# A change to a kernel

A Trainium2 kernel in raw Bass. Each change is traced through the code before it is run; then its result is given, and at the end why.

## The inputs

From the reference program:

~~~python
kernel_name = 'mk_decoder_preln_d2_seqx_r8_e20e03'
~~~

The reference program's inputs, by name, type and shape:

~~~text
x: float32 [64, 128, 128]
ctx_1024: float32 [64, 120, 128]
fside_BxS2_0: float32 [64, 120]
L0_attn_Wq: float32 [128, 128]
L0_attn_Wk: float32 [128, 128]
L0_attn_Wv: float32 [128, 128]
L0_attn_Wp: float32 [128, 128]
L0_attn_bp: float32 [128]
L0_xattn_Wq: float32 [128, 128]
L0_xattn_bq: float32 [128]
L0_xattn_Wk: float32 [128, 128]
L0_xattn_bk: float32 [128]
L0_xattn_Wv: float32 [128, 128]
L0_xattn_bv: float32 [128]
L0_xattn_Wo: float32 [128, 128]
L0_xattn_bo: float32 [128]
L0_ffn_Wm: float32 [128, 128]
L0_ffn_bm: float32 [128]
L0_ffn_expert_emb: float32 [16, 16]
L0_ffn_W1: float32 [16, 16, 64]
L0_ffn_b1: float32 [16, 64]
L0_ffn_W2: float32 [16, 64, 16]
L0_ffn_b2: float32 [16, 16]
L0_ffn_Wo: float32 [128, 128]
L0_ffn_bo: float32 [128]
L1_attn_wq: float32 [128, 128]
L1_attn_bq: float32 [128]
L1_attn_wk: float32 [128, 128]
L1_attn_bk: float32 [128]
L1_attn_wv: float32 [128, 128]
L1_attn_bv: float32 [128]
L1_attn_wo: float32 [128, 128]
L1_attn_bo: float32 [128]
L1_attn_rot_cos: float32 [512, 4]
L1_attn_rot_sin: float32 [512, 4]
L1_xattn_in_proj_weight: float32 [384, 128]
L1_xattn_in_proj_bias: float32 [384]
L1_xattn_out_proj_weight: float32 [128, 128]
L1_xattn_out_proj_bias: float32 [128]
L1_ffn_norm_scale: float32 [128]
L1_ffn_w_router: float32 [8, 128]
L1_ffn_w_up: float32 [8, 512, 128]
L1_ffn_w_down: float32 [8, 128, 256]
~~~

## The kernel

This version passes the check below. Parts that the changes do not touch are left out, as marked.

~~~python
import math
from contextlib import ExitStack
import concourse.bass as bass
from concourse import mybir
F32, F32R = mybir.dt.float32, mybir.dt.float32r
ACT = mybir.ActivationFunctionType
ALU = mybir.AluOpType
AX = mybir.AxisListType
BATCH, SEQ, EMB, CTX = 64, 128, 128, 120
HEADS, HD = 16, 8
G = 2
class Step:
# ... lines 13 to 24 left out
def need(eng, sem, value):
    if not isinstance(value, int) or value > 0:
        eng.wait_ge(sem, value)
class Semaphores:
# ... lines 29 to 31 left out
    def __call__(self, name):
        self.made.append(self.nc.alloc_semaphore(f"{self.tag}_{name}"))
# ... lines 34 to 41 left out
def attention_phase(nc, kind, tag, x_sb, const, stacks, dram):
    cross = kind in ("cross", "weighted")
    linear, scrambled, weighted = kind == "linear", kind == "scrambled", kind == "weighted"
# ... lines 45 to 59 left out
    ctx = ExitStack()
    with ctx:
        def sb(name, shape, dt=F32):
            return ctx.enter_context(nc.sbuf_tensor(f"{tag}_{name}", shape, dt))
        sem = Semaphores(nc, ctx, tag)
        def sem2(name):
            return [sem(f"{name}{r}") for r in range(2)]
        wq, wk, wv = sb("wq", [128, EMB]), sb("wk", [128, EMB]), sb("wv", [128, EMB])
# ... lines 68 to 80 left out
        if scrambled:
            vT, v_stack = sb("vT", [128, 2, qn]), sb("v_stack", [32, 4 * qn])
            k_placed, q_placed, v_placed = sb("k_placed", [128, 2, 4 * qn], F32R), sb("q_placed", [32, 2, 4 * qn], F32R), sb("v_placed", [32, 2, 4 * qn])
            rot, raw, raw_b = sb("rot", [128, 2, 4]), sb("raw", [128, 2, EMB]), sb("raw_b", [1, 2, EMB])
            rope_tmp, rot_b = sb("rope_tmp", [128, 2, 4, 16]), sb("rot_b", [1, 2, EMB])
            query_f, query_r, max_spread = sb("query_f", [128, 16], F32R), sb("query_r", [128, 8]), sb("max_spread", [128, 16 * G, 8], F32R)
# ... lines 87 to 93 left out
        weights_in, stats_done, mv_done = sem("weights_in"), sem("stats_done"), sem("mv_done")
# ... lines 95 to 109 left out
        if scrambled:
            max_spread_done, queries_made = sem("max_spread_done"), sem("queries_made")
# ... lines 112 to 114 left out
            rope_in, rope_mul, rope_add, rope_done = sem("rope_in"), sem("rope_mul"), sem("rope_add"), sem("rope_done")
# ... lines 116 to 141 left out
        n_weights = 8 if not linear else 5
        def pass_waits(eng):
            eng.sem_inc(passed[eng.engine], 1)
        with nc.Block() as block:
            @block.sync
            def _(sp):
# ... lines 148 to 152 left out
                if scrambled:
                    sp.dma_start(raw_b[:, 0, :], dram["bq"]).then_inc(weights_in, 16)
                    sp.dma_start(raw_b[:, 1, :], dram["bk"]).then_inc(weights_in, 16)
                    sp.dma_start(bv[:, 0:1], dram["bv"]).then_inc(weights_in, 16)
                    sp.dma_start(rot[:, 0, :], dram["cos"].broadcast_to([128, 4])).then_inc(rope_in, 16)
                    sp.dma_start(rot[:, 1, :], dram["sin"].broadcast_to([128, 4])).then_inc(rope_in, 16)
                    sp.wait_ge(rope_done, 1)
                    sp.dma_start(bq[:], rot_b[0:1, 0, :]).then_inc(rope_in, 16)
                    sp.dma_start(bk[:], rot_b[0:1, 1, :]).then_inc(rope_in, 16)
                elif not linear:
                    sp.dma_start(bq[:], dram["bq"]).then_inc(weights_in, 16)
                    sp.dma_start(bk[:], dram["bk"]).then_inc(weights_in, 16)
                    sp.dma_start(bv[:], dram["bv"].broadcast_to([128, EMB])).then_inc(weights_in, 16)
# ... lines 166 to 220 left out
            def _(pool):
                pool.wait_ge(weights_in, 16 * n_weights)
                def step(t):
# ... lines 224 to 227 left out
                    pool.tensor_tensor(x_sb[:, t.ds(G), :], x_sb[:, t.ds(G), :],
                                       bo[:].unsqueeze(1).broadcast_to([128, G, EMB]), ALU.add).then_inc(x_biased, 1)
# ... lines 230 to 254 left out
                    if not scrambled:
# ... lines 256 to 258 left out
                        if weighted:
                            a = const["abundance"][:keys, t.ds(G)].unsqueeze(2)
                            pool.tensor_tensor(v_sb[:keys, r], v_raw[:keys, r], a.broadcast_to([keys, G, EMB]), ALU.mult)
                            pool.tensor_tensor(den_w[:keys, r], const["ones"][:keys, 0:32].unsqueeze(1).broadcast_to([keys, G, 32]),
                                               a.broadcast_to([keys, G, 32]), ALU.mult).then_inc(v_ready, 1)
                        else:
                            pool.tensor_copy(v_sb[:keys, r], v_raw[:keys, r]).then_inc(v_ready, 1)
                run_steps(pool, step)
# ... lines 267 to 275 stand in the diff
                    act.wait_ge(logvar_done, s.count(1, 1))
                    need(act, xn_done, s.count(1, -1))
                    act.activation(rstd[:, s.ring, :], logvar[:, s.ring, :], ACT.Exp, scale=-0.5).then_inc(rstd_done, 1)
                def recip_of(s, b):
                    act.wait_ge(values_mm, s.count(8, 4 * b + 4))
                    need(act, recip_ready, s.count(2, b - 1))
                    act.activation(logden[:, b, :], den_ps[:], ACT.Ln, bias=const["eps_den" if linear else "zero"][:]).then_inc(logden_ready, 1)
# ... lines 283 to 285 left out
                def features(t):
                    for w, mm in enumerate((q_mm, k_mm)):
                        src = misc[(pos["q"] + w) % 2][:, 0:qn]
                        act.wait_ge(mm, t.count(1, 1))
                        need(act, feat_done, t.back(2).count(2, w + 1))
                        act.activation(feat[:, t.ring, w, 0, :], src, ACT.Exp)
                        act.activation(feat[:, t.ring, w, 1, :], src, ACT.Relu).then_inc(feat_act, 1)
                def high_parts(t):
                    r = t.ring
                    for w, (mm, hi, parts, bias, n) in enumerate(((q_mm, qhi_ready, q_parts, bq, qn), (k_mm, khi_ready, k_parts, bk, kn))):
                        src = misc[(pos["q"] + w) % 2][:, 0:n]
                        if linear:
                            act.wait_ge(feat_done, t.count(2, w + 1))
                            src = feat[:, r, w, 2, :]
# ... lines 300 to 305 left out
                        if scrambled:
# ... lines 307 to 309 left out
                        act.activation(parts[:, r, 0, :], src, ACT.Identity, bias=const["zero"][:] if linear else bias[:]).then_inc(hi, 1)
# ... lines 311 to 314 left out
                def group_q(t):
                    act.wait_ge(q_in[t.ring], t.half(16 * 4, 1))
# ... lines 317 to 322 stand in the diff
                    if live(t):
                        if cross:
# ... lines 325 to 330 left out
                        if scrambled:
# ... lines 332 to 336 left out
                    for slot in range(SLOTS):
# ... lines 338 to 354 left out
                        if slot == 9 and scrambled and live(t):
                            group_q(t)
# ... lines 357 to 385 stand in the diff
                    for b in range(G):
# ... lines 387 to 392 left out
                def normalise(s):
# ... lines 394 to 396 left out
                    for b in range(G):
                        last = dve.tensor_scalar(xn[:, s.ring, b, :], row_block(s, b), mv[:, s.ring, b, 0:1], rstd[:, s.ring, b:b + 1],
                                                 ALU.subtract, ALU.mult)
                    last.then_inc(xn_done, 1)
                def add_y(s, b):
                    dve.wait_ge(y_mm, s.count(2, b + 1))
                    dve.wait_ge(x_biased, s.count(1, 1))
                    dve.tensor_tensor(row_block(s, b), misc[pos[f"y{b}"] % 2][:, 0:EMB], row_block(s, b), ALU.add).then_inc(y_added, 1)
                def attend(s, b):
                    dve.wait_ge(recip_ready, s.count(2, b + 1))
                    need(dve, y_mm, s.count(2, b - 1))
                    def view(tile, order):
                        return tile.rearrange(f"p (j {order}) -> p j f r", j=4, f=16) if scrambled else tile
# ... lines 410 to 415 stand in the diff
                        need(dve, qlo_ready if w == 0 else klo_ready, t.count(1, -1))
                        dve.scalar_tensor_tensor(out=feat[:, t.ring, w, 2, :], in0=feat[:, t.ring, w, 0, :], scalar=1.0, in1=feat[:, t.ring, w, 1, :],
                                                 op0=ALU.min, op1=ALU.add).then_inc(feat_done, 1)
                def low_parts(t):
                    r = t.ring
                    for w, (hi, lo, parts, bias, n) in enumerate(((qhi_ready, qlo_ready, q_parts, bq, qn), (khi_ready, klo_ready, k_parts, bk, kn))):
                        dve.wait_ge(hi, t.count(1, 1))
                        if linear:
                            dve.tensor_tensor(parts[:, r, 1, :], feat[:, r, w, 2, :], parts[:, r, 0, :], ALU.subtract).then_inc(lo, 1)
                        else:
                            dve.scalar_tensor_tensor(out=parts[:, r, 1, :], in0=misc[(pos["q"] + w) % 2][:, 0:n], scalar=bias[:],
                                                     in1=parts[:, r, 0, :], op0=ALU.add, op1=ALU.subtract).then_inc(lo, 1)
                def take_values(t):
# ... lines 429 to 431 left out
                    if scrambled:
                        need(dve, v_in[r], t.half(16 * 4))
                        dve.tensor_scalar(vT[:, r, :], bank[:, 0:qn], bv[:, 0:1], None, ALU.add).then_inc(vT_ready, 1)
                    else:
                        src = bank[:keys, 0:G * EMB].rearrange("p (b e) -> p b e", b=G)
                        need(dve, v_ready, t.count(1, -1))
                        if linear:
                            dve.tensor_copy(v_raw[:keys, r], src).then_inc(vraw_ready, 1)
                        else:
                            dve.tensor_tensor(v_raw[:keys, r], src, bv[:keys].unsqueeze(1).broadcast_to([keys, G, EMB]), ALU.add).then_inc(vraw_ready, 1)
# ... lines 442 to 454 left out
                def maximum(B, n):
# ... lines 456 to 459 left out
                    dve.tensor_reduce(out=negmax[:, B.ring, :].rearrange("p (j q) -> p j q", j=4)[:, :, g * G + b],
                                      in_=score_ps[n % 2][:, 0:4 * keys].rearrange("p (j k) -> p j k", j=4),
                                      axis=AX.X, op=ALU.max, negate=True).then_inc(max_done, 1)
                def spread_maxima(B):
                    dve.wait_ge(max_done, B.count(8, 8))
                    dve.wait_ge(queries_made, 2)
                    need(dve, maxT_mm, B.count(1, 0))
                    dve.tensor_tensor(max_spread[:], negmax[:, B.ring, :].unsqueeze(2).broadcast_to([128, 16 * G, 8]),
                                      query_r[:].unsqueeze(1).broadcast_to([128, 16 * G, 8]), ALU.mult).then_inc(max_spread_done, 1)
                def mask(C, n):
                    dve.wait_ge(scoresT_mm, C.count(8, n + 1))
                    need(dve, values_mm, C.count(8, n - 7))
                    dve.tensor_tensor(probs[:, n, :].rearrange("p (j c) -> p j c", j=4), scoreT_ps[n % 2][:].rearrange("p (j c) -> p j c", j=4),
                                      const["causal"][:].unsqueeze(1).broadcast_to([128, 4, SEQ]), ALU.mult).then_inc(probs_ready, 1)
# ... lines 474 to 509 left out
            def _(pe):
                pe.wait_ge(weights_in, 16 * n_weights)
                if scrambled:
                    pe.wait_ge(rope_done, 1)
                rows = 96 if linear else 97
# ... lines 515 to 657 left out
class ExpertPhase:
    def __init__(self, nc, ctx, tag):
        self.nc, self.ctx, self.tag, self.steps_n = nc, ctx, tag, BATCH // GF
        self.sem = Semaphores(nc, ctx, tag)
    def sb(self, name, shape, dt=F32):
        return self.ctx.enter_context(self.nc.sbuf_tensor(f"{self.tag}_{name}", shape, dt))
# ... lines 664 to 674 left out
def experts_phase(nc, x_sb, const, ins):
    NH, NE, D, I = 8, 16, 16, 64
    with ExitStack() as ctx:
        ph = ExpertPhase(nc, ctx, "f0")
        sb, sem, live = ph.sb, ph.sem, ph.live
        wm, bm = sb("wm", [128, EMB]), sb("bm", [128, 1])
        emb = sb("emb", [128, NH * NE])
        w1_raw, w1_hi, w1 = sb("w1_raw", [96, NE * I]), sb("w1_hi", [96, NE * I], F32R), sb("w1", [96, NE * I], F32R)
        w2, b2 = sb("w2", [128, NE // 2, 32]), sb("b2", [128, 2])
        wo, bo = sb("wo", [128, EMB]), sb("bo", [128, EMB])
        spread = sb("spread", [128, 16, 128], F32R)
# ... lines 686 to 703 left out
        stack_free = sem("stack_free")
        stats_seen, loaded, zeroed, w1_split, prepared = sem("stats_seen"), sem("loaded"), sem("zeroed"), sem("w1_split"), sem("prepared")
        stats_done, mv_done, logvar_done, rstd_done, xn_done, x_biased = (sem(n) for n in (
            "stats_done", "mv_done", "logvar_done", "rstd_done", "xn_done", "x_biased"))
        xnT_mm, lnT_ready, h_mm, hT_ready, hhi_ready, hlo_ready = (sem(n) for n in (
            "xnT_mm", "lnT_ready", "h_mm", "hT_ready", "hhi_ready", "hlo_ready"))
        stacked = [sem(f"stacked{r}") for r in range(2)]
        logits_mm, shifted_ready, expd_ready, route_seq, first_ready, sum_ready = (sem(n) for n in (
            "logits_mm", "shifted_ready", "expd_ready", "route_seq", "first_ready", "sum_ready"))
        second_ready, pool_seq, chosen_ready, wT_mm, whi_ready, wT_ready = (sem(n) for n in (
            "second_ready", "pool_seq", "chosen_ready", "wT_mm", "whi_ready", "wT_ready"))
        hid_mm, act_ready, exp_mm, spread_mm, spread_ready, prod_ready, comb_mm, comb_ready, y_mm, y_added = (sem(n) for n in (
            "hid_mm", "act_ready", "exp_mm", "spread_mm", "spread_ready", "prod_ready", "comb_mm", "comb_ready", "y_mm", "y_added"))
        sums_done = sem("sums_done")
# ... lines 718 to 728 left out
        with nc.Block() as block:
            @block.sync
            def _(sp):
                for dst, name in ((wm, "wm"), (bm, "bm"), (emb, "emb"), (w2, "w2"), (b2, "b2"), (wo, "wo"), (gather, "gather")):
                    sp.dma_start(dst[:], ins[f"f0_{name}"]).then_inc(loaded, 16)
                sp.dma_start(bo[:], ins["f0_bo"].broadcast_to([128, EMB])).then_inc(loaded, 16)
                sp.dma_start(rank[:], ins["f0_rank"].broadcast_to([128, NE])).then_inc(loaded, 16)
                sp.wait_ge(zeroed, 3)
                for rep in range(3):
                    sp.dma_start(w1_raw[32 * rep:32 * rep + D, :], ins["f0_w1"]).then_inc(loaded, 16)
                for row in (D, 64 + D):
                    sp.dma_start(w1_raw[row:row + 1, :], ins["f0_b1"]).then_inc(loaded, 16)
                    for r in range(2):
                        sp.dma_start(raw_words(h_stack[r][row:row + 1, :, :]), const["ones"][0:NH * TOK // 128, :]).then_inc(loaded, 16)
                def step(t):
                    if live(t):
                        need(sp, hid_mm, t.back(1).count(64, 0))
                        sp.sem_inc(stack_free, 1)
                        sp.wait_ge(hlo_ready, t.count(1, 1))
                        for rep, part in enumerate((0, 1, 0)):
                            sp.dma_start(raw_words(h_stack[t.ring][32 * rep:32 * rep + D, :, :]), raw_words(h_parts[:, part, :])) \
                                .then_inc(stacked[t.ring], 16)
                ph.run_steps(sp, step)
            @block.gpsimd
            def _(pool):
                pool.memset(w1_raw[:], 0.0).then_inc(zeroed, 1)
                for r in range(2):
                    pool.memset(h_stack[r][:].bitcast(F32), 0.0).then_inc(zeroed, 1)
                pool.wait_ge(loaded, 16 * N_LOADS)
                pool.sem_inc(prepared, 1)
                def step(t):
                    if not live(t):
                        return
                    pool.wait_ge(hhi_ready, t.count(1, 1))
                    pool.wait_ge(hT_ready, t.count(1, 1))
                    need(pool, stacked[t.back(1).ring], (t.back(1).half(48, 1)) if not t.static or t.off > 0 else 0)
                    pool.tensor_tensor(h_parts[:, 1, :], hT[:], h_parts[:, 0, :], ALU.subtract).then_inc(hlo_ready, 1)
                    pool.wait_ge(route_seq, t.count(8, 7))
                    pool.tensor_tensor(grp(keyed[:]), grp(second[:]), rank[:].unsqueeze(1).broadcast_to([128, GF * NH, NE]), ALU.mult).then_inc(pool_seq, 1)
                    pool.wait_ge(second_ready, t.count(1, 1))
                    need(pool, wT_mm, t.count(1, 0))
                    pool.tensor_tensor(chosen[:], first[:], second[:], ALU.add).then_inc(pool_seq, 1)
                    pool.wait_ge(pool_seq, t.count(4, 2))
                    pool.wait_ge(expd_ready, t.count(1, 1))
                    pool.tensor_tensor(chosen[:], chosen[:], expd[:], ALU.mult).then_inc(pool_seq, 1)
                    pool.wait_ge(pool_seq, t.count(4, 3))
                    pool.wait_ge(sum_ready, t.count(1, 1))
                    pool.tensor_tensor(grp(chosen[:]), grp(chosen[:]), per_head(2), ALU.mult).then_inc(pool_seq, 1)
                    pool.wait_ge(xn_done, t.count(1, 1))
                    pool.tensor_tensor(x_sb[:, t.ds(GF), :], x_sb[:, t.ds(GF), :],
                                       bo[:].unsqueeze(1).broadcast_to([128, GF, EMB]), ALU.add).then_inc(x_biased, 1)
# ... lines 780 to 786 stand in the diff
                    act.wait_ge(logvar_done, s.count(1, 1))
# ... lines 788 to 793 stand in the diff
                        if live(t) and k == 2:
                            act.wait_ge(xnT_mm, t.count(1, 1))
                            act.activation(lnT[:], misc[:], ACT.Copy).then_inc(lnT_ready, 1)
                        if live(t) and k == 4:
                            act.wait_ge(h_mm, t.count(1, 1))
                            need(act, stacked[t.back(1).ring], (t.back(1).half(48, 1)) if not t.static or t.off > 0 else 0)
                            act.activation(h_parts[:, 0, :], misc[:], ACT.Identity, bias=bm[:]).then_inc(hhi_ready, 1)
                            act.activation(hT[:], misc[:], ACT.Identity, bias=bm[:]).then_inc(hT_ready, 1)
                        if k == 7 and (live(t) or live(t.back(-1))):
                            act.preload_act_table_set("natural_log_exp_and_others")
                            if live(t):
                                act.wait_ge(shifted_ready, t.count(1, 1))
                                act.activation(expd[:], shifted[:], ACT.Exp).then_inc(expd_ready, 1)
                            if live(t.back(-1)):
                                rstd_of(t.back(-1))
                            act.preload_act_table(ACT.Gelu)
                        if live(M):
                            for p in range(4):
                                n = 4 * k + p
                                act.wait_ge(hid_mm, M.count(64, n + 1))
                                if p == 0:
                                    need(act, exp_mm, M.count(64, n - 4))
                                act.activation(act_out_of(M, n), hid_bank(M, n)[:], ACT.Gelu).then_inc(act_ready, 1)
                        if live(t) and k == 15:
                            act.wait_ge(wT_mm, t.count(1, 1))
                            act.activation(wT[:, t.ring, 0, :], misc[:], ACT.Copy).then_inc(whi_ready, 1)
# ... lines 820 to 831 stand in the diff
                    for b in range(GF):
                        dve.bn_stats(stats[:, s.ring, b, :], row_block(s, b)).then_inc(stats_done, 1)
                    dve.wait_ge(stats_done, s.count(GF, GF))
                    dve.sem_inc(stats_seen, 1)
# ... lines 836 to 838 left out
                def normalise(s):
# ... lines 840 to 842 left out
                    for b in range(GF):
                        last = dve.tensor_scalar(xn[:, b, :], row_block(s, b), mv[:, s.ring, b, 0:1], rstd[:, s.ring, b:b + 1], ALU.subtract, ALU.mult)
# ... lines 845 to 850 stand in the diff
                    dve.wait_ge(route_seq, s.count(SEQ_N, n))
                def weigh(s, k):
# ... lines 853 to 855 left out
                    dve.scalar_tensor_tensor(out=prod[:, k % 2, :], in0=exp_ps[k % 2][:], scalar=b2[:, k % 2:k % 2 + 1], in1=spread_sb[:, k % 2, :],
                                             op0=ALU.add, op1=ALU.mult).then_inc(prod_ready, 1)
                def route(t, k):
                    ranks = rank[:].unsqueeze(1).broadcast_to([128, GF * NH, NE])
                    if k == 6:
                        dve.wait_ge(logits_mm, t.count(1, 1))
                        need(dve, pool_seq, t.count(4, 0))
                        link(dve.tensor_reduce(out=top[:, 0, :], in_=grp(misc[:]), axis=AX.X, op=ALU.max), t, 1)
                        dve.tensor_tensor(grp(shifted[:]), grp(misc[:]), per_head(0), ALU.subtract).then_inc(shifted_ready, 1)
                    if k == 7:
                        dve.wait_ge(shifted_ready, t.count(1, 1))
                        link(dve.scalar_tensor_tensor(out=grp(keyed[:]), in0=grp(shifted[:]), scalar=0.0, in1=ranks, op0=ALU.is_equal, op1=ALU.mult), t, 2)
# ... lines 868 to 880 left out
                    if k == 11:
                        dve.tensor_reduce(out=top[:, 1, :], in_=grp(expd[:]), axis=AX.X, op=ALU.add).then_inc(sums_done, 1)
                        dve.wait_ge(sums_done, t.count(1, 1))
                        dve.reciprocal(top[:, 2, :], top[:, 1, :]).then_inc(sum_ready, 1)
                def step(t):
                    M, O = t.back(1), t.back(2)
                    for k in range(16):
# ... lines 888 to 902 left out
                        if k == 8 and live(O):
# ... lines 904 to 906 left out
                            dve.tensor_tensor(xs, misc[:], xs, ALU.add).then_inc(y_added, 1)
                        if k == 13 and live(t.back(-1)):
                            normalise(t.back(-1))
                        if k == 15 and live(t):
                            dve.wait_ge(whi_ready, t.count(1, 1))
                            dve.tensor_tensor(wT[:, t.ring, 1, :], misc[:], wT[:, t.ring, 0, :], ALU.subtract).then_inc(wT_ready, 1)
                ph.run_steps(dve, step)
            @block.tensor
            def _(pe):
                pe.wait_ge(prepared, 2)
# ... lines 917 to 991 left out
def mixture_phase(nc, x_sb, const, ins):
    NE, HID = 8, 256
    with ExitStack() as ctx:
        ph = ExpertPhase(nc, ctx, "f1")
        sb, sem, live = ph.sb, ph.sem, ph.live
        w_raw, w_hi, w_lo = sb("w_raw", [128, NE * 2 * HID]), sb("w_hi", [128, NE * 2 * HID], F32R), sb("w_lo", [128, NE * 2 * HID], F32R)
        wd, wr, norm_scale = sb("wd", [128, NE, 2, EMB]), sb("wr", [128, NE]), sb("norm_scale", [128, 1])
        rank = sb("rank", [128, NE])
        eps_both = sb("eps_both", [128, 1])
# ... lines 1001 to 1007 left out
        top = sb("top", [128, 7, GF])
# ... lines 1009 to 1014 stand in the diff
        xr_transposed, xT_ready, xhi_ready, xlo_ready, logits_mm, route_seq, second_exp, weights_ready = (sem(n) for n in (
            "xr_transposed", "xT_ready", "xhi_ready", "xlo_ready", "logits_mm", "route_seq", "second_exp", "weights_ready"))
        gate_mm, u_mm, silu_ready, h_ready, down_mm, y_added = (sem(n) for n in (
# ... lines 1018 to 1020 left out
        def per_token(n):
            return top[:, n, :].unsqueeze(2).broadcast_to([128, GF, NE])
        with nc.Block() as block:
            @block.sync
            def _(sp):
                for dst, name in ((w_raw, "w_up"), (wd, "wd"), (wr, "wr"), (norm_scale, "norm_scale")):
                    sp.dma_start(dst[:], ins[f"f1_{name}"]).then_inc(loaded, 16)
# ... lines 1028 to 1034 stand in the diff
                    if live(t):
                        pool.wait_ge(xn_done, t.count(1, 1))
                        pool.wait_ge(xr_done, t.count(1, 1))
                        pool.tensor_tensor(x_sb[:, t.ds(GF), :], x_sb[:, t.ds(GF), :], xn[:], ALU.add).then_inc(skip_added, 1)
# ... lines 1039 to 1045 stand in the diff
                    act.activation(logvar[:, s.ring, 1, :], mv[:, s.ring, :, 1], ACT.Ln, bias=eps_both[:], scale=1.0 + 1e-6).then_inc(logvar_done, 1)
                    act.wait_ge(logvar_done, s.count(1, 1))
# ... lines 1048 to 1053 stand in the diff
                        if k == 1 and live(t):
                            act.wait_ge(xr_transposed, t.count(1, 1))
                            need(act, logits_mm, t.count(1, 0))
                            act.activation(x_hi[:, t.ring, :], misc[:], ACT.Identity, scale=norm_scale[:]).then_inc(xhi_ready, 1)
                            act.activation(xT[:], misc[:], ACT.Identity, scale=norm_scale[:]).then_inc(xT_ready, 1)
                        if k == 5 and (live(t) or live(t.back(-1))):
                            act.preload_act_table_set("natural_log_exp_and_others")
                            if live(t):
                                act.wait_ge(route_seq, t.count(8, 6))
                                act.activation(top[:, 4, :], top[:, 2, :], ACT.Exp).then_inc(second_exp, 1)
                            if live(t.back(-1)):
                                rstd_of(t.back(-1))
                            act.preload_act_table(ACT.Silu)
                        if live(M):
                            for n in (2 * k, 2 * k + 1):
                                act.wait_ge(gate_mm, M.count(16, n + 1))
                                need(act, h_ready, M.count(16, n - 1))
                                act.activation(silu[:, n % 2, :], gate_ps[n % 2][:], ACT.Silu).then_inc(silu_ready, 1)
# ... lines 1072 to 1081 stand in the diff
                    for b in range(GF):
                        dve.bn_stats(stats[:, s.ring, b, :], row_block(s, b)).then_inc(stats_done, 1)
                    dve.wait_ge(stats_done, s.count(GF, GF))
                    dve.sem_inc(stats_seen, 1)
# ... lines 1086 to 1088 left out
                def normalise(s):
# ... lines 1090 to 1093 left out
                    for dst, which, done in ((xr, 1, xr_done), (xn, 0, xn_done)):
                        for b in range(GF):
                            last = dve.tensor_scalar(dst[:, b, :], row_block(s, b), mv[:, s.ring, b, 0:1], rstd[:, s.ring, which, b:b + 1],
                                                     ALU.subtract, ALU.mult)
# ... lines 1098 to 1109 left out
                def choose_second(t):
                    dve.scalar_tensor_tensor(out=shifted[:], in0=first[:], scalar=-3.0e38, in1=shifted[:], op0=ALU.mult, op1=ALU.add).then_inc(rest_seq, 1)
                    dve.wait_ge(rest_seq, t.count(3, 1))
                    link(dve.tensor_reduce(out=top[:, 2, :], in_=grp(shifted[:]), axis=AX.X, op=ALU.max), t, 6)
                    dve.tensor_tensor(grp(second[:]), grp(shifted[:]), per_token(2), ALU.is_equal).then_inc(rest_seq, 1)
                    dve.wait_ge(rest_seq, t.count(3, 2))
                    dve.tensor_tensor(grp(keyed[:]), grp(second[:]), rank[:].unsqueeze(1).broadcast_to([128, GF, NE]), ALU.mult).then_inc(rest_seq, 1)
                    dve.wait_ge(rest_seq, t.count(3, 3))
                    link(dve.tensor_reduce(out=top[:, 3, :], in_=grp(keyed[:]), axis=AX.X, op=ALU.max), t, 7)
                    link(dve.tensor_tensor(grp(second[:]), grp(keyed[:]), per_token(3), ALU.is_equal), t, 8)
                def weigh_chosen(t):
                    dve.wait_ge(second_exp, t.count(1, 1))
                    dve.tensor_scalar(top[:, 5, :], top[:, 4, :], 1.0, None, ALU.add)
                    dve.tensor_tensor(grp(chosen[:]), grp(second[:]), per_token(4), ALU.mult).then_inc(weights_ready, 1)
                    dve.wait_ge(weights_ready, t.count(3, 1))
                    dve.reciprocal(top[:, 6, :], top[:, 5, :])
                    dve.tensor_tensor(chosen[:], chosen[:], first[:], ALU.add).then_inc(weights_ready, 1)
                    dve.wait_ge(weights_ready, t.count(3, 2))
# ... lines 1128 to 1133 stand in the diff
                        dve.wait_ge(weights_ready, s.count(3, 3))
                        dve.wait_ge(skip_added, s.count(1, 1))
                    else:
                        dve.wait_ge(y_added, s.count(NE, e))
                    for b in range(GF):
                        last = dve.scalar_tensor_tensor(out=row_block(s, b), in0=y_ps[e % 2][:, b * EMB:(b + 1) * EMB],
                                                        scalar=weights[:, s.ring, b * NE + e:b * NE + e + 1], in1=row_block(s, b),
                                                        op0=ALU.mult, op1=ALU.add)
                    last.then_inc(y_added, 1)
                def step(t):
                    M = t.back(1)
                    for k in range(NE):
                        for n in (2 * k, 2 * k + 1):
                            if live(M):
# ... lines 1148 to 1150 left out
                                dve.tensor_tensor(h[:, n % 4, :], u_ps[n % 2][:], silu[:, n % 2, :], ALU.mult).then_inc(h_ready, 1)
                        if k == 1 and live(t):
                            dve.wait_ge(xT_ready, t.count(1, 1))
                            dve.wait_ge(xhi_ready, t.count(1, 1))
                            dve.tensor_tensor(x_lo[:, t.ring, :], xT[:], x_hi[:, t.ring, :], ALU.subtract).then_inc(xlo_ready, 1)
# ... lines 1156 to 1166 left out
                        if live(s):
                            mix(s, e)
# ... lines 1169 to 1175 stand in the diff
                    pe.matmul(ps[:], w_hi[:, col:col + 128], x_l, start=False, stop=False)
                    return pe.matmul(ps[:], w_lo[:, col:col + 128], x_h, start=False, stop=True)
# ... lines 1178 to 1240 left out
def setup_constants(nc, ctx, ins):
    def sb(name, shape, dt=F32):
        return ctx.enter_context(nc.sbuf_tensor(name, shape, dt))
    x_sb = sb("x_sb", [128, BATCH, EMB])
    const = {name: sb(f"const_{name}", shape) for name, shape in (
        ("ident", [128, 128]), ("ones", [128, 128]), ("causal", [128, 128]), ("eps_ln", [128, 1]), ("eps_den", [128, 1]),
        ("eps_rms", [128, 1]), ("zero", [128, 1]), ("abundance", [128, BATCH]))}
    made, loaded = ctx.enter_context(nc.semaphore("made")), ctx.enter_context(nc.semaphore("loaded"))
    with nc.Block() as block:
        @block.sync
        def _(sp):
            for part in range(4):
# ... lines 1253 to 1259 stand in the diff
            pool.memset(const["ones"][:], 1.0).then_inc(made, 1)
            pool.wait_ge(made, 2)
            pool.affine_select(out=const["ident"][:], in_=const["ident"][:], compare_op=ALU.not_equal, fill=1.0, base=0,
                               pattern=[[-1, 128]], channel_multiplier=1)
            pool.affine_select(out=const["causal"][:], in_=const["ones"][:], compare_op=ALU.is_ge, fill=0.0, base=0,
                               pattern=[[1, 128]], channel_multiplier=-1)
        @block.vector
# ... lines 1267 to 1274 stand in the diff
        "q_blocks": [sb(f"q_blocks{r}", [128, 4, 4 * G * SEQ]) for r in range(2)],
        "k_blocks": [sb(f"k_blocks{r}", [128, 4, 4 * G * SEQ]) for r in range(2)],
        "k_stack": [sb(f"k_stack{r}", [128, 4 * G * SEQ]) for r in range(2)],
        "q_hi": [sb(f"q_hi{r}", [128, 4 * G * SEQ]) for r in range(2)],
# ... lines 1279 to 1284 stand in the diff
                pool.memset(stacks["k_stack"][r][:].bitcast(F32), 0.0).then_inc(zeroed, 1)
                pool.memset(stacks["q_hi"][r][:].bitcast(F32), 0.0).then_inc(zeroed, 1)
                pool.memset(stacks["k_blocks"][r][:].bitcast(F32), 0.0).then_inc(zeroed, 1)
            pool.wait_ge(zeroed, 6)
            for r in range(2):
                pool.memset(stacks["k_stack"][r][96:97, :].bitcast(F32), 1.0)
        @block.vector
        def _(dve):
            for r in range(2):
                dve.memset(stacks["q_blocks"][r][:].bitcast(F32), 0.0)
# ... lines 1295 to 1305 stand in the diff
        attention_pair("stacks0", (("linear", "a0"), ("cross", "c0")))
        if "f0" in phases:
            experts_phase(nc, x_sb, const, ins)
        attention_pair("stacks1", (("scrambled", "a1"), ("weighted", "c1")))
        if "f1" in phases:
            mixture_phase(nc, x_sb, const, ins)
        stored = ctx.enter_context(nc.semaphore("stored"))
        with nc.Block() as block:
            @block.sync
            def _(sp):
                for part in range(4):
                    n = BATCH // 4
                    sp.dma_start(out[part * n:(part + 1) * n].rearrange("b s e -> s b e"), x_sb[:, part * n:(part + 1) * n, :]).then_inc(stored, 16)
                sp.wait_ge(stored, 64)
# ... lines 1320 to 1337 left out
    for tag, (wq, wk, wv, wo, bq, bk, bv, bo) in {
        "c0": [a[f"L0_xattn_{n}"] for n in ("Wq", "Wk", "Wv", "Wo", "bq", "bk", "bv", "bo")],
        "c1": [w[:128], w[128:256], w[256:], wo, b[:128], b[128:256], b[256:], bo],
    }.items():
# ... lines 1342 to 1362 left out
~~~

## The check

Each version is built for the chip and then run in the instruction-level simulator with its race detector on. The run must end, and the outputs must be finite and agree with the reference within bounds. A version can fail by a data race, a semaphore race, a deadlock, NaN or inf, wrong values, a read of memory that it has not written, or a refusal by the build. The simulator fills memory that was never written with NaN and refuses most reads of bytes that still belong to an earlier tile.

## Change 1, to the kernel above

~~~diff
--- before.py
+++ after.py
@@ -267,9 +267,6 @@
             @block.scalar
             def _(act):
                 act.preload_act_table_set("natural_log_exp_and_others")
-                act.wait_ge(weights_in, 16 * n_weights)
-                if scrambled:
-                    act.wait_ge(rope_in, 64)
                 def rstd_of(s):
                     act.wait_ge(mv_done, s.count(1, 1))
                     act.activation(logvar[:, s.ring, :], mv[:, s.ring, :, 1], ACT.Ln, bias=const["eps_ln"][:]).then_inc(logvar_done, 1)
@@ -317,6 +314,9 @@
                     need(act, scores_mm, t.back(1).count(8, 0))
                     act.activation(grouped(q_hi[t.ring][0:32, :]), placed(q_placed[:, t.ring, :]), ACT.Copy).then_inc(q_grouped, 1)
                 rstd_of(Step(0, 0))
+                act.wait_ge(weights_in, 16 * n_weights)
+                if scrambled:
+                    act.wait_ge(rope_in, 64)
                 def step(t):
                     C = t.back(2)
                     r = t.ring
@@ -357,29 +357,6 @@
                 run_steps(act, step)
             @block.vector
             def _(dve):
-                dve.wait_ge(weights_in, 16 * n_weights)
-                if scrambled:
-                    ident = const["ident"][:]
-                    dve.tensor_reduce(out=query_f[:], in_=ident.rearrange("p (f r) -> p f r", r=8), axis=AX.X, op=ALU.max).then_inc(queries_made, 1)
-                    dve.tensor_reduce(out=query_r[:], in_=ident.rearrange("p (f r) -> p r f", r=8), axis=AX.X, op=ALU.max).then_inc(queries_made, 1)
-                    dve.wait_ge(rope_in, 32)
-                    turns = 0
-                    for src, rows in ((raw, 128), (raw_b, 1)):
-                        for w in range(2):
-                            out = (wq, wk)[w][:] if rows == 128 else rot_b[:, w, :]
-                            pair = src[:, w, :].rearrange("p (i e f) -> p e i f", e=2, f=16)
-                            turned = out.rearrange("p (i e f) -> p e i f", e=2, f=16)
-                            cos, sin = (rot[0:rows, n, :].unsqueeze(2).broadcast_to([rows, 4, 16]) for n in range(2))
-                            for e, (p, q, op) in enumerate(((cos, sin, ALU.subtract), (sin, cos, ALU.add))):
-                                need(dve, rope_add, turns)
-                                dve.tensor_tensor(rope_tmp[0:rows, 0], pair[:, 0], p, ALU.mult).then_inc(rope_mul, 1)
-                                dve.tensor_tensor(rope_tmp[0:rows, 1], pair[:, 1], q, ALU.mult).then_inc(rope_mul, 1)
-                                turns += 1
-                                dve.wait_ge(rope_mul, 2 * turns)
-                                dve.tensor_tensor(turned[:, e], rope_tmp[0:rows, 0], rope_tmp[0:rows, 1], op).then_inc(rope_add, 1)
-                    dve.wait_ge(rope_add, turns)
-                    dve.sem_inc(rope_done, 1)
-                    dve.wait_ge(rope_in, 64)
                 def row_block(s, b):
                     return x_sb[:, s.ds1(G, b), :].rearrange("p a e -> p (a e)")
                 def stats_of(s):
@@ -410,6 +387,29 @@
                     dve.tensor_tensor(view(attended[:, b, :], "r f"), view(out_ps[:], "f r"), view(recip[:, b, :], "f r"), ALU.mult).then_inc(attended_ready, 1)
                 stats_of(Step(0, 0))
                 normalise(Step(0, 0))
+                dve.wait_ge(weights_in, 16 * n_weights)
+                if scrambled:
+                    ident = const["ident"][:]
+                    dve.tensor_reduce(out=query_f[:], in_=ident.rearrange("p (f r) -> p f r", r=8), axis=AX.X, op=ALU.max).then_inc(queries_made, 1)
+                    dve.tensor_reduce(out=query_r[:], in_=ident.rearrange("p (f r) -> p r f", r=8), axis=AX.X, op=ALU.max).then_inc(queries_made, 1)
+                    dve.wait_ge(rope_in, 32)
+                    turns = 0
+                    for src, rows in ((raw, 128), (raw_b, 1)):
+                        for w in range(2):
+                            out = (wq, wk)[w][:] if rows == 128 else rot_b[:, w, :]
+                            pair = src[:, w, :].rearrange("p (i e f) -> p e i f", e=2, f=16)
+                            turned = out.rearrange("p (i e f) -> p e i f", e=2, f=16)
+                            cos, sin = (rot[0:rows, n, :].unsqueeze(2).broadcast_to([rows, 4, 16]) for n in range(2))
+                            for e, (p, q, op) in enumerate(((cos, sin, ALU.subtract), (sin, cos, ALU.add))):
+                                need(dve, rope_add, turns)
+                                dve.tensor_tensor(rope_tmp[0:rows, 0], pair[:, 0], p, ALU.mult).then_inc(rope_mul, 1)
+                                dve.tensor_tensor(rope_tmp[0:rows, 1], pair[:, 1], q, ALU.mult).then_inc(rope_mul, 1)
+                                turns += 1
+                                dve.wait_ge(rope_mul, 2 * turns)
+                                dve.tensor_tensor(turned[:, e], rope_tmp[0:rows, 0], rope_tmp[0:rows, 1], op).then_inc(rope_add, 1)
+                    dve.wait_ge(rope_add, turns)
+                    dve.sem_inc(rope_done, 1)
+                    dve.wait_ge(rope_in, 64)
                 def finish_features(t):
                     for w in range(2):
                         dve.wait_ge(feat_act, t.count(2, w + 1))
@@ -780,7 +780,6 @@
                 ph.run_steps(pool, step)
             @block.scalar
             def _(act):
-                act.wait_ge(prepared, 1)
                 def rstd_of(s):
                     act.wait_ge(mv_done, s.count(1, 1))
                     act.activation(logvar[:, s.ring, :], mv[:, s.ring, :, 1], ACT.Ln, bias=const["eps_ln"][:]).then_inc(logvar_done, 1)
@@ -788,6 +787,7 @@
                     act.activation(rstd[:, s.ring, :], logvar[:, s.ring, :], ACT.Exp, scale=-0.5).then_inc(rstd_done, 1)
                 act.preload_act_table_set("natural_log_exp_and_others")
                 rstd_of(Step(0, 0))
+                act.wait_ge(prepared, 1)
                 def step(t):
                     M = t.back(1)
                     for k in range(16):
@@ -820,12 +820,6 @@
                 ph.run_steps(act, step)
             @block.vector
             def _(dve):
-                dve.wait_ge(prepared, 1)
-                dve.tensor_copy(spread[:].rearrange("p a (e o) -> p (a e) o", o=16), const["ident"][:].unsqueeze(2).broadcast_to([128, 128, 16]))
-                dve.tensor_copy(w1_hi[:], w1_raw[:]).then_inc(w1_split, 1)
-                dve.wait_ge(w1_split, 1)
-                dve.tensor_copy(w1[0:64, :], w1_hi[0:64, :])
-                dve.tensor_tensor(w1[64:96, :], w1_raw[64:96, :], w1_hi[64:96, :], ALU.subtract).then_inc(prepared, 1)
                 def row_block(s, b):
                     return x_sb[:, s.ds1(GF, b), :].rearrange("p a e -> p (a e)")
                 def stats_of(s):
@@ -845,6 +839,12 @@
                     last.then_inc(xn_done, 1)
                 stats_of(Step(0, 0))
                 normalise(Step(0, 0))
+                dve.wait_ge(prepared, 1)
+                dve.tensor_copy(spread[:].rearrange("p a (e o) -> p (a e) o", o=16), const["ident"][:].unsqueeze(2).broadcast_to([128, 128, 16]))
+                dve.tensor_copy(w1_hi[:], w1_raw[:]).then_inc(w1_split, 1)
+                dve.wait_ge(w1_split, 1)
+                dve.tensor_copy(w1[0:64, :], w1_hi[0:64, :])
+                dve.tensor_tensor(w1[64:96, :], w1_raw[64:96, :], w1_hi[64:96, :], ALU.subtract).then_inc(prepared, 1)
                 SEQ_N = 8
                 def link(ins_, s, n):
                     ins_.then_inc(route_seq, 1)
@@ -1009,6 +1009,7 @@
         silu, h = sb("silu", [128, 2, TOK]), sb("h", [128, 4, TOK])
         banks = [ctx.enter_context(nc.psum_tensor(f"f1_bank{n}", [128, 512], F32)) for n in range(7)]
         gate_ps, u_ps, y_ps, misc = banks[0:2], banks[2:4], banks[4:6], banks[6]
+        eps_made = sem("eps_made")
         stats_seen, loaded, prepared, w_split, rest_seq = sem("stats_seen"), sem("loaded"), sem("prepared"), sem("w_split"), sem("rest_seq")
         stats_done, mv_done, logvar_done, rstd_done, xn_done, xr_done, skip_added = (sem(n) for n in (
             "stats_done", "mv_done", "logvar_done", "rstd_done", "xn_done", "xr_done", "skip_added"))
@@ -1028,7 +1029,7 @@
                 sp.dma_start(rank[:], ins["f1_rank"].broadcast_to([128, NE])).then_inc(loaded, 16)
             @block.gpsimd
             def _(pool):
-                pool.memset(eps_both[:], 1e-5 * 1e-6).then_inc(prepared, 1)
+                pool.memset(eps_both[:], 1e-5 * 1e-6).then_inc(eps_made, 1)
                 pool.wait_ge(loaded, 16 * 5)
                 pool.sem_inc(prepared, 1)
                 def step(t):
@@ -1039,7 +1040,7 @@
                 ph.run_steps(pool, step)
             @block.scalar
             def _(act):
-                act.wait_ge(prepared, 2)
+                act.wait_ge(eps_made, 1)
                 def rstd_of(s):
                     act.wait_ge(mv_done, s.count(1, 1))
                     act.activation(logvar[:, s.ring, 0, :], mv[:, s.ring, :, 1], ACT.Ln, bias=const["eps_ln"][:])
@@ -1048,6 +1049,7 @@
                     act.activation(rstd[:, s.ring, :, :], logvar[:, s.ring, :, :], ACT.Exp, scale=-0.5).then_inc(rstd_done, 1)
                 act.preload_act_table_set("natural_log_exp_and_others")
                 rstd_of(Step(0, 0))
+                act.wait_ge(prepared, 1)
                 def step(t):
                     M = t.back(1)
                     for k in range(NE):
@@ -1072,10 +1074,6 @@
                 ph.run_steps(act, step)
             @block.vector
             def _(dve):
-                dve.wait_ge(prepared, 2)
-                dve.tensor_copy(w_hi[:], w_raw[:]).then_inc(w_split, 1)
-                dve.wait_ge(w_split, 1)
-                dve.tensor_tensor(w_lo[:], w_raw[:], w_hi[:], ALU.subtract).then_inc(prepared, 1)
                 def row_block(s, b):
                     return x_sb[:, s.ds1(GF, b), :].rearrange("p a e -> p (a e)")
                 def stats_of(s):
@@ -1128,6 +1126,10 @@
                     dve.tensor_tensor(grp(weights[:, t.ring, :]), grp(chosen[:]), per_token(6), ALU.mult).then_inc(weights_ready, 1)
                 stats_of(Step(0, 0))
                 normalise(Step(0, 0))
+                dve.wait_ge(prepared, 1)
+                dve.tensor_copy(w_hi[:], w_raw[:]).then_inc(w_split, 1)
+                dve.wait_ge(w_split, 1)
+                dve.tensor_tensor(w_lo[:], w_raw[:], w_hi[:], ALU.subtract).then_inc(prepared, 1)
                 def mix(s, e):
                     dve.wait_ge(down_mm, s.count(NE, e + 1))
                     if e == 0:
@@ -1169,7 +1171,7 @@
                 ph.run_steps(dve, step)
             @block.tensor
             def _(pe):
-                pe.wait_ge(prepared, 3)
+                pe.wait_ge(prepared, 2)
                 def up(ps, s, col):
                     x_h, x_l = x_hi[:, s.ring, :], x_lo[:, s.ring, :]
                     pe.matmul(ps[:], w_hi[:, col:col + 128], x_h, start=True, stop=False)
@@ -1253,7 +1255,6 @@
                 n = BATCH // 4
                 sp.dma_start(x_sb[:, part * n:(part + 1) * n, :], ins["x"][part * n:(part + 1) * n].rearrange("b s e -> s b e")).then_inc(loaded, 16)
             sp.dma_start(const["abundance"][:CTX, :], ins["abundance"]).then_inc(loaded, 16)
-            sp.wait_ge(loaded, 16 * 5)
         @block.gpsimd
         def _(pool):
             pool.memset(const["ident"][:], 0.0).then_inc(made, 1)
@@ -1267,8 +1268,8 @@
         def _(dve):
             for name, value in (("eps_ln", 1e-5), ("eps_den", 1e-6), ("eps_rms", 1e-6), ("zero", 0.0)):
                 dve.memset(const[name][:], value)
-    return x_sb, const
-def setup_stacks(nc, ctx, tag):
+    return x_sb, const, loaded
+def setup_stacks(nc, ctx, tag, loaded):
     def sb(name, shape):
         return ctx.enter_context(nc.sbuf_tensor(f"{tag}_{name}", shape, F32R))
     stacks = {
@@ -1279,6 +1280,9 @@
     }
     zeroed = Semaphores(nc, ctx, tag)("zeroed")
     with nc.Block() as block:
+        @block.sync
+        def _(sp):
+            sp.wait_ge(loaded, 16 * 5)
         @block.gpsimd
         def _(pool):
             for r in range(2):
@@ -1295,11 +1299,11 @@
     return stacks
 def decoder(nc, ins, out, phases=ALL_PHASES):
     with ExitStack() as ctx:
-        x_sb, const = setup_constants(nc, ctx, ins)
+        x_sb, const, loaded = setup_constants(nc, ctx, ins)
         def attention_pair(tag, pair):
             with ExitStack() as pair_ctx:
                 pair = [(kind, p) for kind, p in pair if p in phases]
-                stacks = setup_stacks(nc, pair_ctx, tag) if pair else None
+                stacks = setup_stacks(nc, pair_ctx, tag, loaded) if pair or tag == "stacks0" else None
                 for kind, p in pair:
                     names = [k for k in ("wq", "wk", "wv", "wo", "bo", "bq", "bk", "bv", "cos", "sin") if f"{p}_{k}" in ins]
                     attention_phase(nc, kind, p, x_sb, const, stacks, {**{k: ins[f"{p}_{k}"] for k in names}, "ctx": ins["ctx"]})
~~~

### Trace

1. Hunks in order.
 - Attention ACT: the waits on `weights_in` and `rope_in` move from the top to after `rstd_of(Step(0, 0))`.
 - Attention DVE: the `weights_in` wait, `query_f`/`query_r` and the rotation of `wq`, `wk`, `rot_b` (semaphores `queries_made`, `rope_mul`, `rope_add`, `rope_done`, `rope_in`) move to after `normalise(Step(0, 0))`.
 - Experts ACT: `wait_ge(prepared, 1)` moves after the first `rstd_of`.
 - Experts DVE: the `prepared` wait, `spread`, `w1_hi`, `w1` move after the first `normalise`.
 - Mixture: new semaphore `eps_made`; the memset of `eps_both` increments it instead of `prepared`; ACT waits on it first and on `prepared` 1 later; the DVE split of `w_raw` moves; the PE threshold goes from 3 to 2.
 - Setup: `sp.wait_ge(loaded, 16 * 5)` leaves the constants block and enters the `setup_stacks` block; `loaded` is returned and passed on; stacks are also built whenever the tag is "stacks0".

2. Attention, the early ACT read. `rstd_of(Step(0,0))` waits `mv_done >= 1`, then reads `mv` and `const["eps_ln"]`. The `eps_ln` bytes come from `dve.memset(const[name][:], value)` in the constants block, which closes before this one. Neither operand comes from a weight load or from the rotation. The Ln and Exp follow `preload_act_table_set("natural_log_exp_and_others")`, still first; the Trainium skill's ScalarE page says that set holds both exp and ln, so the table is right.

3. Attention, a possible cycle in the scrambled kind. Does ACT wait on DVE while DVE waits on ACT? The new DVE order is stats, `normalise`, `weights_in`, rotation, `rope_done`, `rope_in` 64. The new ACT order is `mv_done` 1, Ln, `logvar_done` 1, Exp giving `rstd_done` 1, then `weights_in`, then `rope_in` 64. DVE needs `rstd_done`, which ACT gives before its wait for `rope_in`. SP holds at `rope_done` 1 after its first loads; DVE reaches it after 4 sources times 2 halves = 8 turns (`rope_mul` 16, `rope_add` 8). SP then issues the `bq` and `bk` copies, taking `rope_in` from 32 to 64, and both ACT and DVE go on. Had only the DVE part moved, with ACT still waiting for 64 first, a cycle would exist; both moved, so there is none. The waits inside `normalise` are in left-out lines; the printed part needs only `x_sb`, `mv` and `rstd`.

4. Rotation data. `rope_in >= 32` can be met only by the cos and sin loads, since the next two copies are issued after `rope_done`. `raw_b` is counted in `weights_in`, waited just before. The `rope_tmp` orderings (`need(dve, rope_add, turns)`, `rope_mul` 2*turns) moved as one block: turn 0 waits for no `rope_add`, turn 3 waits `rope_add` 3, the last waits `rope_mul` 16. PE keeps both `weights_in` and `rope_done`. `query_f` and `query_r` are still made before `rope_done`, and `spread_maxima` still waits `queries_made` 2.

5. Names in the DVE function. The rotation assigns `out`, `pair`, `src`, `rows`, `e`, `p`, `q` locally. Could an early call read one of them before assignment? The printed body of `normalise` uses `xn`, `row_block`, `mv`, `rstd` and its own `s`, `b`, `last`; `row_block` uses `x_sb`. The moved block reads `raw`, `rot`, `wq`, `wk` from the outer scope. None is unbound in the printed lines.

6. Early reads of `x_sb` by the first phase. The constants block may now end with the five loads in flight. The next block, `setup_stacks`, holds `sp.wait_ge(loaded, 16 * 5)`: four parts of x plus abundance, 5 * 16 = 80. The DMA page says only the full count shows that all data landed; 80 is the full total, so no partial mixture meets it. Its other engines only memset the stacks, separate live allocations beside `x_sb`. Does the close of that block hold DVE until SP has passed? The base version depended on the same thing: SP alone waited in the constants block, and later blocks on other engines read `x_sb`. The ACT and PE streams do not appear in the constants block yet read its constants afterwards, so the block close covers all engines. `a0` follows with `stats_of` after that close.

7. `loaded` life and the second use. `loaded` is entered in the decoder's `ctx`, which stays open for the whole function. At stacks1 SP waits for 80 again on a semaphore that stays at 80; met at once. With the tag clause, stacks0 is always built, so the wait is never skipped. The other semaphores called `loaded` carry tags f0 and f1.

8. Experts. `prepared` receives 1 from Pool after `loaded` 16 * N_LOADS, then 1 from DVE after the `w1` split. DVE waits 1 before splitting, so 1 can only be Pool's; PE waits 2. ACT's first operand that needs a load is `bm` at k == 4, after its `prepared` wait. The early DVE work reads `x_sb`, `stats`, `mv`, `rstd`. Progress: `mv_done`, then `rstd_done`, then `normalise`, then the split; Pool waits on neither before its increment. The `spread` and `w1` readers sit behind PE's threshold of 2. The second `w1` write carries the increment and the `w1[0:64]` copy precedes it, as one unchanged group.

9. Mixture counts. Old total: memset 1, Pool 1, DVE 1 = 3. New: Pool 1, DVE 1 = 2, plus `eps_made` 1. ACT waits `eps_made` 1 before the Ln whose bias is `eps_both`, so the memset's write, with the increment on the instruction itself, is ordered ahead. DVE waits `prepared` 1, which follows `loaded` 80 (five loads), before reading `w_raw`; it then posts 2, and PE's 2 covers both `w_hi` and `w_lo`. Could ACT's wait for 1 be met by DVE's increment? DVE itself first needs 1, so Pool is always first. `norm_scale` is read by ACT at k == 1, after `prepared` 1. `xr` and `xn` in the early `normalise` need only `x_sb`, `mv` and `rstd`.

10. Same-engine neighbours. `normalise` ends writing `xn`; the moved splits touch `spread`, `w1`, `w_hi`, `w_lo`, `rope_tmp`, none shared with it. The internal waits `w1_split` 1 and `w_split` 1 stay between each rounded copy and the subtraction that reads it. No SBUF is added, and one semaphore is new.

11. Weighing. The riskiest new access is `stats_of(Step(0, 0))` on `x_sb` in the first phase, closed by `sp.wait_ge(loaded, 16 * 5)` in the stacks block before it. Next is the scrambled rotation, whose cycle is avoided because ACT's `rope_in` wait moved behind `rstd_of`. The `prepared` thresholds agree with their increments. The remaining doubt lies in the left-out waits of `normalise` and the loop helpers. The forecast is that the version passes.

Verdict before the run: it passes the check (chance of passing: 92 in 100).

### Result

The version passed the check.

## Why change 1 passed

A near version failed with a semaphore race:

~~~text
SemaphoreRace: Pool (I-14755) increments semaphore 104:f1_prepared from 1 to 2 and is not ordered after Activation (I-14808)'s wait for it >= 1, which can be met by Pool (I-14753) (incremented it to 1) and also by this update: on hardware the wait may pass after either.
~~~

From that version to this one:

~~~diff
--- before.py
+++ after.py
@@ -1010,4 +1010,5 @@
         banks = [ctx.enter_context(nc.psum_tensor(f"f1_bank{n}", [128, 512], F32)) for n in range(7)]
         gate_ps, u_ps, y_ps, misc = banks[0:2], banks[2:4], banks[4:6], banks[6]
+        eps_made = sem("eps_made")
         stats_seen, loaded, prepared, w_split, rest_seq = sem("stats_seen"), sem("loaded"), sem("prepared"), sem("w_split"), sem("rest_seq")
         stats_done, mv_done, logvar_done, rstd_done, xn_done, xr_done, skip_added = (sem(n) for n in (
@@ -1029,5 +1030,5 @@
             @block.gpsimd
             def _(pool):
-                pool.memset(eps_both[:], 1e-5 * 1e-6).then_inc(prepared, 1)
+                pool.memset(eps_both[:], 1e-5 * 1e-6).then_inc(eps_made, 1)
                 pool.wait_ge(loaded, 16 * 5)
                 pool.sem_inc(prepared, 1)
@@ -1040,5 +1041,5 @@
             @block.scalar
             def _(act):
-                act.wait_ge(prepared, 1)
+                act.wait_ge(eps_made, 1)
                 def rstd_of(s):
                     act.wait_ge(mv_done, s.count(1, 1))
@@ -1049,5 +1050,5 @@
                 act.preload_act_table_set("natural_log_exp_and_others")
                 rstd_of(Step(0, 0))
-                act.wait_ge(prepared, 2)
+                act.wait_ge(prepared, 1)
                 def step(t):
                     M = t.back(1)
@@ -1126,5 +1127,5 @@
                 stats_of(Step(0, 0))
                 normalise(Step(0, 0))
-                dve.wait_ge(prepared, 2)
+                dve.wait_ge(prepared, 1)
                 dve.tensor_copy(w_hi[:], w_raw[:]).then_inc(w_split, 1)
                 dve.wait_ge(w_split, 1)
@@ -1171,5 +1172,5 @@
             @block.tensor
             def _(pe):
-                pe.wait_ge(prepared, 3)
+                pe.wait_ge(prepared, 2)
                 def up(ps, s, col):
                     x_h, x_l = x_hi[:, s.ring, :], x_lo[:, s.ring, :]
~~~

The place that could most easily have broken is the early read of `eps_both`. ACT can now take the second Ln of its first `rstd_of`, the one with `bias=eps_both[:]`, before the f1 weights are in, so it needs a signal for the memset alone. The near version used the first count of `prepared`: the memset raised it to 1, ACT did `act.wait_ge(prepared, 1)`, and Pool later did `pool.sem_inc(prepared, 1)`.

The message names `f1_prepared`: Pool I-14753 raises it to 1, Pool I-14755 raises it from 1 to 2, and I-14755 is not ordered after the wait of Activation I-14808. Pool raises `prepared` only twice in the near version, so I-14753 is the memset and I-14755 the `sem_inc`. The message faults a second increment that can also meet the wait and is ordered neither after that wait nor after the memset's increment, which the wait counts.

Here `eps_made` has one increment, on the memset, so `act.wait_ge(eps_made, 1)` has one source. `prepared` loses that count: Pool makes 1 after `loaded` 80, and DVE makes 2 only after its own `dve.wait_ge(prepared, 1)` and the split. ACT's wait for 1 can also be outstanding when DVE adds, yet the run accepts that: Pool's 1 necessarily comes first. PE waits 2.

On a chip. No chip run of this version is shown, and a pass in the simulator leaves that open.

The trace in hindsight. The forecast was right. Step 9 decided it: it recounted `prepared` at 2 and `eps_made` at 1, and asked whether another increment could meet ACT's wait. Steps 3 and 5 rest partly on left-out lines of `normalise`, and step 3's cycle with only the DVE part moved is not run. The pass settles, for the simulator, the open doubt over those waits and the loop helpers, and that the `loaded` wait moved into the stacks block still orders the first read of `x_sb`.

To carry over. When a wait is lowered to an earlier count of a semaphore so that an engine starts sooner, check whether a later increment of that semaphore can come while the wait is pending without being ordered after the increment the wait is meant for.
